# A change to a kernel

A Trainium2 kernel in raw Bass. Each change is traced through the code before it is run; then its result is given, and at the end why.

## The inputs

From the reference program:

~~~python
kernel_name = 'mk_lm_tower_d1_tok_ids512_r4_5c5a82'
~~~

The reference program's inputs, by name, type and shape:

~~~text
x: int32 [16, 512]
L0_tok_W: float32 [128, 50257]
L0_attn_W1: float32 [128, 10]
L0_attn_W2: float32 [10, 128]
L0_ffn_router_w1: float32 [128, 128]
L0_ffn_router_b1: float32 [128]
L0_ffn_router_w2: float32 [8, 128]
L0_ffn_router_b2: float32 [8]
L0_ffn_norm_s_w: float32 [128]
L0_ffn_norm_s_b: float32 [128]
L0_ffn_norm_t_w: float32 [128]
L0_ffn_norm_t_b: float32 [128]
L0_ffn_sp_in_w: float32 [4, 384, 128]
L0_ffn_sp_in_b: float32 [4, 384]
L0_ffn_sp_out_w: float32 [4, 128, 128]
L0_ffn_sp_out_b: float32 [4, 128]
L0_ffn_tq_w: float32 [4, 128, 128]
L0_ffn_tq_b: float32 [4, 128]
L0_ffn_tk_w: float32 [4, 128, 128]
L0_ffn_tk_b: float32 [4, 128]
L0_ffn_tv_w: float32 [4, 128, 128]
L0_ffn_tv_b: float32 [4, 128]
L0_ffn_tp_w: float32 [4, 128, 128]
L0_ffn_tp_b: float32 [4, 128]
L0_ffn_cross_in_w: float32 [384, 128]
L0_ffn_cross_in_b: float32 [384]
L0_ffn_cross_out_w: float32 [128, 128]
L0_ffn_cross_out_b: float32 [128]
L0_ffn_norm_mlp_w: float32 [128]
L0_ffn_norm_mlp_b: float32 [128]
L0_ffn_mlp_w1: float32 [512, 128]
L0_ffn_mlp_b1: float32 [512]
L0_ffn_mlp_w2: float32 [128, 512]
L0_ffn_mlp_b2: float32 [128]
~~~

## The kernel

This version passes the check below. Parts that the changes do not touch are left out, as marked.

~~~python
from contextlib import ExitStack
import concourse.bass as bass
from concourse import mybir
ALU = mybir.AluOpType
ACT = mybir.ActivationFunctionType
AX_X = mybir.AxisListType.X
F32 = mybir.dt.float32
BF16 = mybir.dt.bfloat16
I32 = mybir.dt.int32
U32 = mybir.dt.uint32
P = 128
B, T = 16, 512
NB = T // P
H, HD = 8, 16
K = 4
# ... lines 16 to 22 left out
GQ = H // 4
# ... lines 24 to 36 left out
OUTPUT_AT, KEEP_AT = 29, 31
PROJECT_PARTS, OUTPUT_PARTS = (1, 1, 4), 2
LAG = 8
TILES = H * NB
RL, RC = 3, 3
W_Q, W_K, W_V, W_BQ, W_BK, W_BV = 0, P, 2 * P, 3 * P, 3 * P + 1, 3 * P + 2
# ... lines 43 to 51 stand in the diff
    return not isinstance(b, int) or 0 <= b < B
def desk_count(i):
    n = 3
    for j in range(i):
        n += sum(exists(j + DESK_BATCH[u]) for s in DESK for u in s)
    return n
DESK_FIRST = desk_count(STEADY[0])
DESK_USES = sum(len(s) for s in DESK)
def desk_use(name, b):
    if name[0] in "qkv" and name[1] == "S" and isinstance(b, int) and b == 0:
        return "qkv".index(name[0])
    i = b - DESK_BATCH[name]
    order = [u for s in DESK for u in s]
    at = order.index(name)
    if isinstance(i, int):
        return desk_count(i) + sum(exists(i + DESK_BATCH[u]) for u in order[:at])
    return DESK_FIRST + DESK_USES * (i - STEADY[0]) + at
def unit_no(kind, b):
    if kind == "C":
        return 3 * B - 1 if isinstance(b, int) and b == B - 1 else 3 * b + 4
    if isinstance(b, int) and b == 0:
        return "ST".index(kind)
    return 3 * b - 1 + "ST".index(kind)
def ring_place(kind, b, n, ring):
    steady = {"S": -1, "T": 0, "C": 4}
    u = unit_no(kind, b) if isinstance(b, int) else steady[kind] % 3
    assert 3 * TILES % ring == 0
    return (TILES * u + n) % ring
def at_least(eng, sem, value):
    if not isinstance(value, int) or value > 0:
        eng.wait_ge(sem, value)
def program(nc, x_ids, table, w12, router_w1, router_b1, router_w2, router_b2, norms, s_in, s_out, t_in, t_out,
            c_in, c_out, c_bias, mlp_w1, mlp_b1, mlp_w2, mlp_b2, out):
    out_v = out.rearrange("b (n p) d -> b p n d", p=P)
    with ExitStack() as ctx:
        ident = ctx.enter_context(nc.sbuf_tensor("ident", [P, P], F32))
        low = ctx.enter_context(nc.sbuf_tensor("low", [P, 1], F32))
        high = ctx.enter_context(nc.sbuf_tensor("high", [P, 1], F32))
        eps_t = ctx.enter_context(nc.sbuf_tensor("eps_t", [P, NB], F32))
        minus_half = ctx.enter_context(nc.sbuf_tensor("minus_half", [P, NB], F32))
        norm_cols = ctx.enter_context(nc.sbuf_tensor("norm_cols", [P, 6], F32))
        expert = ctx.enter_context(nc.sbuf_tensor("expert", [1, 2 * B], I32))
        X = ctx.enter_context(nc.sbuf_tensor("X", [P, B * NB, P + 2], F32))
        xhatT = ctx.enter_context(nc.sbuf_tensor("xhatT", [P, B, T], F32))
        psum = ctx.enter_context(nc.psum_tensor("psum", [P, 8, 512], F32))
        scrap = ctx.enter_context(nc.sbuf_tensor("scrap", [1, 1], F32))
        shared = (scrap, ident, low, high, eps_t, minus_half, norm_cols, expert, X, xhatT, psum)
        embed_and_mix(nc, shared, x_ids, table, w12, router_w1, router_b1, router_w2, router_b2, norms, out_v)
        attend(nc, shared, s_in, s_out, t_in, t_out, c_in, c_out, c_bias)
# ... lines 101 to 111 left out
def pair_of(b, odd):
    return b // 2 if isinstance(b, int) else (b - odd) // 2
def settle(nc, scrap):
    nc.vector.memset(scrap[:], 0.0)
def tokens(tile, b, n):
    return tile[:, bass.ds(NB * b + n, 1), 0:P].rearrange("p o d -> p (o d)")
def embed_and_mix(nc, shared, x_ids, table, w12, router_w1, router_b1, router_w2, router_b2, norms, out_v):
    scrap, ident, low, high, eps_t, minus_half, norm_cols, expert, X, xhatT, psum = shared
    with ExitStack() as ctx:
        def sb(name, shape, dt=F32):
            return ctx.enter_context(nc.sbuf_tensor(name, shape, dt))
        def sem(name):
            return ctx.enter_context(nc.semaphore(name))
# ... lines 125 to 203 left out
        with nc.Block() as block:
            @block.sync
            def _(sp):
# ... lines 207 to 213 left out
                def stack(pair):
                    at_least(sp, stacked, 16 * 2 * NPROD * pair)
                    sp.wait_ge(lr_lo, 2 * pair + 2)
                    both = bass.ds(2 * pair, 2)
                    for g in range(NPROD):
                        sp.dma_start(qsd[HD * g:HD * g + HD, both, :], parts[0:HD, Q_PARTS[g], both, :])\
                            .then_inc(stacked, 16)
                        sp.dma_start(ksd[HD * g:HD * g + HD, both, :], parts[32:32 + HD, K_PARTS[g], both, :])\
                            .then_inc(stacked, 16)
# ... lines 223 to 231 left out
                with sp.Fori(0, B) as b:
                    sp.wait_ge(h2_ready, b + 1)
                    sp.dma_start(out_v[bass.ds(b, 1), :, :, :].rearrange("b p n d -> p (b n) d"),
                                 h[:, bass.ds(NB * b, NB), :]).then_inc(h2_saved, 16)
                sp.wait_ge(r_dve, 10)
                sp.dma_start(expert[:], rid_i[:]).then_inc(expert_in, 16)
# ... lines 238 to 240 left out
            def _(pool):
# ... lines 242 to 268 left out
                def root(stats, var, done, number, mv, vare, rstd, used=None):
                    pool.wait_ge(stats, number + 1)
                    at_least(pool, done, number)
                    nc.gpsimd.tensor_tensor(vare[:], mv[:, :, 1], eps_t[:], ALU.add).then_inc(var, 1)
# ... lines 273 to 283 left out
            def _(dve):
# ... lines 285 to 301 left out
                nc.vector.tensor_reduce(high[:], ident[:].rearrange("p (j r) -> p j r", r=32)[:, :, HD:32],
                                        mybir.AxisListType.XY, ALU.add).then_inc(halves, 1)
# ... lines 304 to 319 left out
                def first_norm(b, odd):
# ... lines 321 to 326 left out
                    if exists(b - MAX_LAG):
                        for k in range(2):
                            dve.wait_ge(scored, 2 * (b - MAX_LAG) + k + 1)
                            nc.vector.tensor_reduce(mx[:, bass.ds(NB * (b - MAX_LAG) + 2 * k, 2)],
                                                    psum[:, 2 * k:2 * k + 2, :], AX_X, ALU.max).then_inc(reduced, 1)
# ... lines 332 to 347 left out
                def second_norms(b, odd):
# ... lines 349 to 362 left out
                    if exists(b - 2):
                        dve.wait_ge(rstd3, b - 1)
                        at_least(dve, xh_ready, b - 2)
                        nc.vector.scalar_tensor_tensor(out=shift3[:], in0=mv3[:, :, 0], scalar=-1.0, in1=rstd3_t[:],
                                                       op0=ALU.mult, op1=ALU.mult).then_inc(shift_ready, 1)
# ... lines 368 to 379 left out
                nc.vector.tensor_copy(pooled[:], psum[:, POOLED, 0:B]).then_inc(r_dve, 1)
                dve.wait_ge(r_pe, 2)
                nc.vector.tensor_tensor(rl[:], psum[0:B, 1, 0:2 * K], rb2[:], ALU.add).then_inc(r_dve, 1)
# ... lines 383 to 385 left out
                nc.vector.tensor_scalar(rsc[:, 1:2], rsc[:, 0:1], -1.0, None, ALU.mult).then_inc(r_dve, 1)
# ... lines 387 to 389 left out
                nc.vector.tensor_scalar(rl[:], rex[:], rsc[:, 3:4], None, ALU.mult).then_inc(r_dve, 1)
# ... lines 391 to 403 left out
                nc.vector.tensor_scalar(rid_i[:], rid[:], float(K), float(K - 1), ALU.add, ALU.min).then_inc(r_dve, 1)
            @block.scalar
            def _(act):
                def factors(b, odd):
                    if exists(b):
                        act.wait_ge(stats1, b + 1)
                        at_least(act, rstd1, b)
                        nc.scalar.activation(std[:], mv[:, :, 1], ACT.Sqrt, bias=eps_t[:, 0:1]).then_inc(std1, 1)
                    if exists(b - 1):
                        act.wait_ge(lr_ready, b)
                        nc.scalar.activation(parts[:, 0, bass.ds(b - 1, 1), :].rearrange("p o t -> p (o t)"),
                                             psum[0:64, LR, :], ACT.Copy).then_inc(lr_hi, 1)
# ... lines 416 to 419 left out
                    if exists(b):
                        act.wait_ge(turned1, b + 1)
                        at_least(act, lr_ready, b)
                        nc.scalar.activation(xT[:], psum[:, TURN, :], ACT.Copy).then_inc(xT_ready, 1)
# ... lines 424 to 427 left out
                def soften(b, odd):
                    act.wait_ge(logits_in, b + 1)
                    at_least(act, summed, b - 1)
                    nc.scalar.activation(probs[:, odd, :, :], psum[:, 0:4, :], ACT.Exp, scale=SCALE_D).then_inc(exped, 1)
                def keep(b, odd):
                    act.wait_ge(x_ready, b + 1)
                    act.wait_ge(summed, b + 1)
                    nc.scalar.activation(X[:, bass.ds(NB * b, NB), 0:P], xs[:, odd, :, :], ACT.Copy).then_inc(x_stored, 1)
                    act.wait_ge(turned2, b + 1)
                    nc.scalar.activation(xhatT[:, bass.ds(b, 1), :].rearrange("p o t -> p (o t)"),
                                         psum[:, TURN, :], ACT.Copy).then_inc(xhatT_kept, 1)
                def again(b, odd):
                    act.wait_ge(shift_ready, b + 1)
                    at_least(act, turned2, b)
                    for n in range(NB):
                        last = nc.scalar.activation(xh[:, n, :], xs[:, odd, n, :], ACT.Identity,
                                                    bias=shift3[:, n:n + 1], scale=rstd3_t[:, n:n + 1])
# ... lines 445 to 455 left out
                nc.scalar.activation(rh[:], psum[:, 0, 0:B], ACT.Gelu, bias=rb1[:]).then_inc(r_act, 1)
                act.wait_ge(r_dve, 4)
                nc.scalar.activation(rex[:], rl[:], ACT.Exp, bias=rsc[:, 1:2], accum_out=rsc[:, 2:3]).then_inc(r_act, 1)
            @block.tensor
            def _(pe):
# ... lines 461 to 468 left out
                def factors(b, odd):
                    if isinstance(b, int) and b == HALF_AT:
                        turn_maxima(0)
                    if exists(b - SCORE_LAG):
                        c = b - SCORE_LAG
                        pe.wait_ge(stacked, 16 * 2 * NPROD * (pair_of(c, odd) + 1))
                        for n in range(NB):
                            if n % 2 == 0:
                                at_least(pe, reduced, 2 * c - 1 + n // 2)
                            last = nc.tensor.matmul(
                                psum[:, n, :], qsd[0:RA, bass.ds(c, 1), P * n:P * n + P].rearrange("p o t -> p (o t)"),
                                ksd[0:RA, bass.ds(c, 1), :].rearrange("p o t -> p (o t)"), start=True, stop=True)
                            if n % 2 == 1:
                                last.then_inc(scored, 1)
                    if exists(b):
                        pe.wait_ge(normed1, b + 1)
                        at_least(pe, xT_ready, b)
                        for n in range(NB):
                            last = nc.tensor.transpose(psum[:, TURN, P * n:P * n + P], xs[:, odd, n, :], ident[:])
                        last.then_inc(turned1, 1)
                    if exists(b):
                        pe.wait_ge(xT_ready, b + 1)
                        at_least(pe, lr_rem, b)
                        nc.tensor.matmul(psum[0:64, LR, :], w12_t[:], xT[:], start=True, stop=True).then_inc(lr_ready, 1)
                halves_of_pairs(pe, factors, (SCORE_LAG + 1) // 2 + 1, B // 2, (B + SCORE_LAG + 1) // 2)
                turn_maxima(1)
                def logits(b):
                    at_least(pe, exped, b)
                    for n in range(NB):
                        last = nc.tensor.matmul(
                            psum[:, n, :], ksd[0:RB, bass.ds(b, 1), P * n:P * n + P].rearrange("p o t -> p (o t)"),
                            qsd[0:RB, bass.ds(b, 1), :].rearrange("p o t -> p (o t)"), start=True, stop=True)
                    last.then_inc(logits_in, 1)
                def mix(b, odd):
                    pe.wait_ge(exped, b + 1)
                    at_least(pe, h2_ready, b)
                    for n in range(NB):
                        for s in range(NB):
                            last = nc.tensor.matmul(
                                psum[:, 4 + n // 2, 256 * (n % 2):256 * (n % 2) + P + 1],
                                probs[:, odd, s, P * n:P * n + P],
                                X[:, bass.ds(NB * b + s, 1), 0:P + 1].rearrange("p o d -> p (o d)"),
                                start=(s == 0), stop=(s == NB - 1))
                    last.then_inc(summed, 1)
                def turn(b, odd):
                    pe.wait_ge(x_ready, b + 1)
                    for n in range(NB):
                        last = nc.tensor.matmul(psum[:, POOLED, bass.ds(b, 1)], xs[:, odd, n, :], mean_col[:],
# ... lines 517 to 520 left out
                    for n in range(NB):
                        last = nc.tensor.transpose(psum[:, TURN, P * n:P * n + P], xh[:, n, :], ident[:])
                    last.then_inc(turned2, 1)
                def mix_and_turn(b, odd):
                    if isinstance(b, int) and b == B // 2 - 3:
# ... lines 526 to 539 left out
                nc.tensor.matmul(psum[:, 0, 0:B], rw1[:], pooled[:], start=True, stop=True).then_inc(r_pe, 1)
                pe.wait_ge(r_act, 1)
                nc.tensor.matmul(psum[0:B, 1, 0:2 * K], rh[:], rw2[:], start=True, stop=True).then_inc(r_pe, 1)
def attend(nc, shared, s_in, s_out, t_in, t_out, c_in, c_out, c_bias):
    scrap, ident, low, high, eps_t, minus_half, norm_cols, expert, X, xhatT, psum = shared
    with ExitStack() as ctx:
        def sb(name, shape, dt=F32):
            return ctx.enter_context(nc.sbuf_tensor(name, shape, dt))
        def sem(name):
            return ctx.enter_context(nc.semaphore(name))
        KINDS = "STC"
        ident_bf = sb("ident_bf", [P, P], BF16)
# ... lines 552 to 558 stand in the diff
        va = {k: sb(f"va_{k}", [P, NB, GQ, 4, 32]) for k in KINDS}
        mx = {k: sb(f"mx_{k}", [P, TILES]) for k in KINDS}
        xn = sb("xn", [P, T])
# ... lines 562 to 568 stand in the diff
        parts = [sb(f"parts_{c}", [P, NPART, T], BF16) for c in "qk"]
        ng = sb("ng2", [TILES, P])
        ng_r = sb("ng2_r", [TILES, P])
        ng_p = sb("ng2_p", [TILES, NPART, P], BF16)
        probs = sb("probs2", [P, 2, 4, T])
        u_all = sb("u_all", [P, T])
        s_all = sb("s_all", [P, T])
        u_high = sb("u_high", [P, T])
        s_high = sb("s_high", [P, T])
        s_right = sb("s_right", [P, T])
# ... lines 579 to 589 stand in the diff
        desk_free = sem("desk_free")
        hi_done, rem_done, mid_done, lo_done = (sem(n) for n in ("hi_done", "rem_done", "mid_done", "lo_done"))
        v_ready = {k: sem(f"v_ready_{k}") for k in KINDS}
        stack_in = {k: sem(f"stack_in_{k}") for k in KINDS}
        rows_in = {k: sem(f"rows_in_{k}") for k in KINDS}
        scored = sem("scored2")
# ... lines 596 to 606 left out
        o_ready = sem("o_ready")
        x_biased = sem("x_biased")
        LOGITS, SUMS, DESK_BANK = RL, RL + RC, RL + RC + 1
        desk = psum[:, DESK_BANK, :]
        sums = psum[:, SUMS, :]
        def affine_no(i, slot):
            if isinstance(i, int) and i == B:
                return 3 * (B - 1) + 2
            return 3 * i + 1 + slot if not isinstance(i, int) or i else 1 + slot
        def input_no(name, b):
            if name == "xres":
                return affine_no(b + 1, 0)
            if isinstance(b, int) and b == 0:
                return ("xn", "xt").index(name)
            return affine_no(b - 1, 1 + ("xn", "xt").index(name))
        def units(i, slot):
            return ((("T", i), ("S", i), ("C", i - 2), ("T", i - 1)),
                    (("C", i - 1), ("T", i), ("S", i), ("C", i - 2)),
                    (("S", i + 1), ("C", i - 1), ("T", i), ("S", i)))[slot]
        def before(kind, b):
            if kind == "T":
                return "S", b
            if kind == "C":
                return ("C", b - 1) if isinstance(b, int) and b == B - 1 else ("T", b + 1)
# ... lines 631 to 636 stand in the diff
            for i in range(STEADY[0]):
                for slot in range(3):
                    slot_program(i, slot)
            nc.disable_value_cache = True
            with eng.Fori(STEADY[0], STEADY[1]) as i:
                for slot in range(3):
# ... lines 643 to 647 left out
        with nc.Block() as block:
            @block.sync
            def _(sp):
                def weights(kind, b, tile, packs, done, use):
                    if isinstance(b, int) and b >= B:
                        return
                    if not isinstance(b, int) or b >= 1:
# ... lines 655 to 660 stand in the diff
                            sp.wait_ge(logits_in, TILES * (unit_no(kind, b - 1) + 1))
                        for c, (tile, order) in enumerate(((qs[kind], Q_PARTS), (ks[kind], K_PARTS))):
                            sp.wait_ge(lo_done, 2 * unit_no(kind, b) + c + 1)
                            sp.wait_ge(mid_done, 2 * unit_no(kind, b) + c + 1)
                            for g in range(NPROD):
                                sp.dma_start(tile[HD * g:HD * g + HD, :, :],
                                             parts[c][:, order[g], :]).then_inc(stack_in[kind], 16)
                def slot_program(i, slot):
                    (kn, bn), _, (kb, bb), _ = units(i, slot)
                    if exists(bb):
                        sp.wait_ge(neg_step, 5 * (unit_no(kb, bb) + 1))
                        for k in range(NPART):
                            sp.dma_start(qs[kb][RA + k:RA + k + 1, :, :].rearrange("o h (n t) -> o (h n) t", t=P),
                                         ng_p[:, k, :]).then_inc(rows_in[kb], 16)
                    if slot == 0:
# ... lines 676 to 689 stand in the diff
                def affine(to, b, norm, name):
                    number = input_no(name, b)
                    at_least(pool, affine_done, number)
                    w, s = (norm_cols[:, c:c + 1].broadcast_to([P, T]) for c in (2 * norm, 2 * norm + 1))
                    nc.gpsimd.tensor_tensor(scaled[:], xhatT[:, bass.ds(b, 1), :].rearrange("p o t -> p (o t)"), w,
                                            ALU.mult).then_inc(scaled_in, 1)
                    pool.wait_ge(scaled_in, number + 1)
                    nc.gpsimd.tensor_tensor(to[:], scaled[:], s, ALU.add).then_inc(affine_done, 1)
                def split(kind, b):
                    if not exists(b):
                        return
                    for c in range(2):
                        n = 2 * unit_no(kind, b) + c
# ... lines 703 to 706 left out
                    for c in range(2):
                        pool.wait_ge(mid_done, 2 * unit_no(kind, b) + c + 1)
                        nc.gpsimd.tensor_tensor(parts[c][:, 2, :], rem[c][:], parts[c][:, 1, :], ALU.subtract)\
                            .then_inc(lo_done, 1)
                def slot_program(i, slot):
                    (kn, bn), _, _, (ko, bo) = units(i, slot)
                    split(kn, bn)
                    if exists(bo):
                        u = unit_no(ko, bo)
                        pool.wait_ge(high_out, u + 1)
                        pool.wait_ge(low_out, u + 1)
                        nc.gpsimd.tensor_tensor(s_all[:], s_all[:], s_high[:], ALU.add).then_inc(s_merged, 1)
                        nc.gpsimd.tensor_tensor(u_all[:], u_all[:], u_high[:], ALU.add).then_inc(u_merged, 1)
                    if slot == 0 and exists(i - 1):
                        if not isinstance(i, int) or i >= 2:
                            pool.wait_ge(desk_free, desk_use("oT", i - 2) + 1)
                        affine(xres, i - 1, 1, "xres")
                    if slot == 1 and exists(i - 2):
                        xb = X[:, bass.ds(NB * (i - 2), NB), 0:P]
                        nc.gpsimd.tensor_tensor(xb, xb, ob[:].unsqueeze(1).broadcast_to([P, NB, P]), ALU.add)\
                            .then_inc(x_biased, 1)
                    if exists(bo):
# ... lines 729 to 737 stand in the diff
                    if slot == 2 and exists(i + 1):
                        pool.wait_ge(desk_full, desk_use("vT", i) + 1)
                        affine(xt, i + 1, 1, "xt")
                affine(xn, 0, 0, "xn")
                nc.gpsimd.memset(mask_row[:], 0.0)
                nc.gpsimd.memset(mask_col[:], 0.0)
                for k in KINDS:
                    last = nc.gpsimd.memset(va[k][:], 1.0)
                last.then_inc(ones_in, 1)
                split("S", 0)
# ... lines 748 to 752 left out
                affine(xt, 0, 1, "xt")
                pool.wait_ge(w_fixed, 48)
                whole_loop(pool, slot_program)
            @block.vector
            def _(dve):
                nc.vector.memset(ks["S"][RA:P, :, :], 1.0)
                nc.vector.tensor_copy(ident_bf[:], ident[:])
                def reduce(kind, b, n):
                    u = unit_no(kind, b)
                    dve.wait_ge(scored, TILES * u + n + 1)
                    last_key = P * (n % NB + 1) if kind == "T" else T
                    nc.vector.tensor_reduce(mx[kind][:, n:n + 1], psum[:, ring_place(kind, b, n, RL), 0:last_key], AX_X, ALU.max)\
                        .then_inc(reduced, 1)
                def negate(kind, b):
                    u = unit_no(kind, b)
                    dve.wait_ge(desk_full, desk_use("m" + kind, b) + 1)
                    nc.vector.tensor_scalar(ng[:], desk[0:TILES, 0:P], -1.0, None, ALU.mult).then_inc(desk_free, 1)
                    dve.wait_ge(desk_free, desk_use("m" + kind, b) + 1)
                    if before(kind, b):
                        pk, pb = before(kind, b)
# ... lines 773 to 780 left out
                def values(kind, b):
                    if not exists(b):
                        return
                    dve.wait_ge(desk_full, desk_use("v" + kind, b) + 1)
                    if not isinstance(b, int) or b >= 1:
                        dve.wait_ge(summed, 8 * (unit_no(kind, b - 1) + 1))
                    for g in range(GQ):
                        last = nc.vector.tensor_tensor(
                            va[kind][:, :, g, :, HD * g:HD * g + HD],
                            desk.rearrange("p (n g j d) -> p n g j d", n=NB, g=GQ, j=4)[:, :, g],
                            w_in[kind][:, W_BV + 64 * g:W_BV + 64 * g + 64].rearrange("p (j d) -> p j d", j=4)
                            .unsqueeze(1).broadcast_to([P, NB, 4, HD]), ALU.add)
                        if g == 0:
                            last.then_inc(v_ready[kind], 1)
                        else:
                            last.then_inc(desk_free, 1)
                def swap(kind, b):
                    u = unit_no(kind, b)
# ... lines 799 to 803 left out
                def slot_program(i, slot):
                    (kn, bn), (ka, ba), (kb, bb), (ko, bo) = units(i, slot)
                    for n in range(TILES):
# ... lines 807 to 812 left out
                        if exists(bo):
                            if n == SWAP_AT:
                                swap(ko, bo)
                            if n == KEEP_AT and ko == "T":
                                at = desk_use("oT", bo)
                                dve.wait_ge(desk_full, at + 1)
                                dve.wait_ge(affine_done, input_no("xres", bo) + 1)
                                if not isinstance(bo, int) or bo >= 1:
                                    dve.wait_ge(desk_full, desk_use("vC", bo - 1) + 1)
                                nc.vector.scalar_tensor_tensor(out=t_outT[:], in0=desk, scalar=w_out["T"][:, O_B:O_B + 1],
                                                               in1=xres[:], op0=ALU.add, op1=ALU.add)\
                                    .then_inc(desk_free, 1)
                            if n == KEEP_AT and ko == "C":
                                dve.wait_ge(desk_full, desk_use("oC", bo) + 1)
                                dve.wait_ge(x_biased, bo + 1)
                                xb = X[:, bass.ds(NB * bo, NB), 0:P]
                                nc.vector.tensor_tensor(xb, xb, desk.rearrange("p (n d) -> p n d", n=NB), ALU.add)\
# ... lines 830 to 835 stand in the diff
                last.then_inc(consts, 1)
                whole_loop(dve, slot_program)
            @block.scalar
            def _(act):
                def project(kind, b, c):
                    if not exists(b):
                        return
# ... lines 843 to 849 stand in the diff
                        pk, pb = before(kind, b)
                        act.wait_ge(stack_in[pk], 16 * 2 * NPROD * (pb + 1))
                    nc.scalar.activation(parts[c][:, 0, :], f32[c][:], ACT.Copy).then_inc(hi_done, 1)
                def middle(kind, b, c):
                    if not exists(b):
                        return
                    act.wait_ge(rem_done, 2 * unit_no(kind, b) + c + 1)
                    nc.scalar.activation(parts[c][:, 1, :], rem[c][:], ACT.Copy).then_inc(mid_done, 1)
                def exponential(kind, b, n):
                    u = unit_no(kind, b)
# ... lines 860 to 863 left out
                    nc.scalar.activation(probs[:, n // 4 % 2, n % 4, t0:T], psum[:, LOGITS + ring_place(kind, b, n, RC), t0:T], ACT.Exp,
                                         scale=SCALE).then_inc(exped, 1)
                def second_group(kind, b):
                    u = unit_no(kind, b)
# ... lines 868 to 871 left out
                def reciprocal(kind, b):
                    u = unit_no(kind, b)
# ... lines 874 to 876 left out
                    at_least(act, o_ready, u)
                    nc.scalar.activation(s_recip[:], s_log[:], ACT.Exp, scale=-1.0).then_inc(recip, 1)
                def slot_program(i, slot):
                    (kn, bn), _, (kb, bb), (ko, bo) = units(i, slot)
                    for n in range(TILES):
                        if n == GROUP_2_AT and exists(bo):
                            second_group(ko, bo)
                        if n == RECIP_AT and exists(bo):
                            reciprocal(ko, bo)
# ... lines 886 to 889 left out
                                middle(kn, bn, c)
                        if n == GROUP_1_AT and exists(bb):
                            u = unit_no(kb, bb)
                            act.wait_ge(summed, 8 * u + 4)
                            at_least(act, swapped, u)
# ... lines 895 to 906 stand in the diff
                            exponential(kb, bb, n - LAG)
                nc.scalar.add_instruction(mybir.InstLoadActFuncSet(
                    name=nc.get_next_instruction_name(), engine=mybir.EngineType.Activation, ins=[], outs=[],
                    act_func_set_id=EXP_AND_LN))
                project("S", 0, 0)
                project("S", 0, 1)
                middle("S", 0, 0)
                middle("S", 0, 1)
                whole_loop(act, slot_program)
            @block.tensor
            def _(pe):
# ... lines 918 to 937 stand in the diff
                            last = nc.tensor.matmul(desk[:, P * n:P * n + P], source[:, P * n:P * n + P],
                                                    w_in[kind][:, W_V:W_V + P], start=True, stop=True)
                    if part == PROJECT_PARTS[c] - 1:
                        last.then_inc(desk_full, 1)
                def score(kind, b, n):
                    u = unit_no(kind, b)
# ... lines 944 to 948 left out
                    last = nc.tensor.matmul(psum[:, ring_place(kind, b, n, RL), 0:keys], qs[kind][0:RA, hd, P * tb:P * tb + P],
                                            ks[kind][0:RA, hd, 0:keys], start=True, stop=True)
                    if kind == "T":
                        last = nc.tensor.matmul(psum[:, ring_place(kind, b, n, RL), P * tb:keys], ident_bf[:], mask_row[:],
                                                start=False, stop=True, skip_group_check=True)
                    last.then_inc(scored, 1)
                def logits(kind, b, n):
                    u = unit_no(kind, b)
# ... lines 957 to 960 left out
                    bank = LOGITS + ring_place(kind, b, n, RC)
                    last = nc.tensor.matmul(psum[:, bank, t0:T], ks[kind][0:RB, hd, P * s:P * s + P],
                                            qs[kind][0:RB, hd, t0:T], start=True, stop=True)
                    if kind == "T":
                        last = nc.tensor.matmul(psum[:, bank, t0:t0 + P], ident_bf[:], mask_col[:],
                                                start=False, stop=True, skip_group_check=True)
                    last.then_inc(logits_in, 1)
                def weigh(kind, b, q):
                    u = unit_no(kind, b)
                    g, s = q // NB, q % NB
                    pe.wait_ge(exped, TILES * u + 4 * q + 4)
                    if q == 0:
                        pe.wait_ge(v_ready[kind], b + 1)
                        pe.wait_ge(desk_free, desk_use("v" + kind, b) + 1)
# ... lines 975 to 981 left out
                                                stop=(kind == "T" or s == NB - 1), skip_group_check=(kind == "T"))
                    last.then_inc(summed, 1)
                def output(kind, b, part):
                    u = unit_no(kind, b)
                    if part == 0:
# ... lines 987 to 993 stand in the diff
                        for n in range(width // P * part, width // P * (part + 1)):
                            last = nc.tensor.matmul(desk[:, P * n:P * n + P], oT[:, P * n:P * n + P],
                                                    w_out[kind][:, O_W:O_W + P], start=True, stop=True)
                    else:
                        last = nc.tensor.matmul(desk[:, at], w_out[kind][:, O_W:O_W + P], oT[:, at],
                                                start=True, stop=True)
                    if part == OUTPUT_PARTS - 1:
                        last.then_inc(desk_full, 1)
                def slot_program(i, slot):
                    (kn, bn), (ka, ba), (kb, bb), (ko, bo) = units(i, slot)
                    for n in range(TILES):
                        if exists(ba):
                            score(ka, ba, n)
                        if n == TURN_AT and exists(bb):
                            pe.wait_ge(reduced, TILES * (unit_no(kb, bb) + 1))
                            at_least(pe, desk_free, desk_use("m" + kb, bb))
                            nc.tensor.transpose(desk[0:TILES, 0:P], mx[kb][:], ident[:]).then_inc(desk_full, 1)
# ... lines 1011 to 1013 left out
                        if n < LAG and exists(bo):
                            logits(ko, bo, TILES - LAG + n)
                        if n >= LAG and exists(bb):
                            logits(kb, bb, n - LAG)
                        if n % 4 == WEIGH_AT:
                            q = (n - LAG) // 4 - 1
                            if q < 0 and exists(bo):
# ... lines 1021 to 1027 stand in the diff
                        project("S", 0, c, part)
# ... lines 1029 to 1034 stand in the diff
    with ExitStack() as ctx:
        def sb(name, shape, dt=F32):
            return ctx.enter_context(nc.sbuf_tensor(name, shape, dt))
        def sem(name):
            return ctx.enter_context(nc.semaphore(name))
        w1 = sb("w1", [P, F])
# ... lines 1041 to 1062 left out
        with nc.Block() as block:
            @block.sync
            def _(sp):
                for tile, source in ((w1, mlp_w1), (b1, mlp_b1), (w2, mlp_w2), (b2, mlp_b2)):
                    sp.dma_start(tile[:], source).then_inc(loaded, 16)
                def fetch(b, odd):
                    sp.dma_start(h2[:, odd, :, :], out_v[bass.ds(b, 1), :, :, :].rearrange("b p n d -> p (b n) d"))\
# ... lines 1070 to 1072 left out
                def store(b, odd):
                    sp.wait_ge(y_ready, b + 1)
                    sp.dma_start(out_v[bass.ds(b, 1), :, :, :].rearrange("b p n d -> p (b n) d"), y[:, odd, :, :])\
# ... lines 1076 to 1087 left out
            def _(pool):
                def sequence(b, odd):
                    if exists(b):
                        pool.wait_ge(stats, b + 1)
                        nc.gpsimd.tensor_tensor(vare[:], mv[:, :, 1], eps_t[:], ALU.add).then_inc(var, 1)
                        pool.wait_ge(var, b + 1)
                        nc.gpsimd.tensor_tensor(rstd[:], vare[:], minus_half[:], ALU.pow).then_inc(root, 1)
                    if exists(b - 4):
                        c = b - 4
                        if isinstance(c, int) and c == 0:
# ... lines 1098 to 1100 left out
                        nc.gpsimd.tensor_tensor(base[:], h2[:, odd, :, :], X[:, bass.ds(NB * c, NB), 0:P], ALU.add)\
                            .then_inc(base_a, 1)
                        pool.wait_ge(base_a, c + 1)
                        nc.gpsimd.tensor_tensor(base[:], base[:], b2[:].unsqueeze(1).broadcast_to([P, NB, P]), ALU.add)\
# ... lines 1105 to 1107 left out
            def _(dve):
# ... lines 1109 to 1125 left out
                def finish(b, odd):
# ... lines 1127 to 1129 left out
                    nc.vector.tensor_tensor(y[:, odd, :, :], base[:], psum[:, DOWN[odd], :]
                                            .rearrange("p (n d) -> p n d", n=NB), ALU.add).then_inc(y_ready, 1)
                def scale_shift(b, odd):
                    dve.wait_ge(turned, b + 1)
                    at_least(dve, up_done, F // P * (b - 1))
                    nc.vector.tensor_scalar(hT[:, odd, :], psum[:, TURN[odd], :], norm_cols[:, 4:5], norm_cols[:, 5:6],
                                            ALU.mult, ALU.add).then_inc(hT_ready, 1)
# ... lines 1137 to 1148 left out
            def _(act):
# ... lines 1150 to 1153 left out
                def gelu(b, odd):
                    at_least(act, down_done, b - 1)
                    for f in range(F // P):
                        act.wait_ge(up_done, F // P * b + f + 1)
                        nc.scalar.activation(gT[:, odd, f, :], psum[:, 1 + f, :], ACT.Gelu, bias=b1[:, f:f + 1])\
# ... lines 1159 to 1161 left out
            def _(pe):
                pe.wait_ge(loaded, 64)
                def turn(b, odd):
                    pe.wait_ge(normed, b + 1)
                    at_least(pe, hT_ready, b - 1)
                    for n in range(NB):
                        last = nc.tensor.transpose(psum[:, TURN[odd], P * n:P * n + P], xs[:, odd, n, :], ident[:])
                    last.then_inc(turned, 1)
                def up(b, odd):
                    pe.wait_ge(hT_ready, b + 1)
                    for f in range(F // P):
                        at_least(pe, gelu_done, F // P * (b - 1) + f + 1)
                        nc.tensor.matmul(psum[:, 1 + f, :], w1[:, P * f:P * f + P], hT[:, odd, :], start=True, stop=True)\
                            .then_inc(up_done, 1)
                def down(b, odd):
                    pe.wait_ge(gelu_done, F // P * b + F // P)
                    at_least(pe, y_ready, b - 1)
                    for n in range(NB):
                        for f in range(F // P):
                            last = nc.tensor.matmul(psum[:, DOWN[odd], P * n:P * n + P], gT[:, odd, f, P * n:P * n + P],
# ... lines 1182 to 1191 left out
def kernel(**inputs):
    import numpy as np
    from concourse import bacc
    from concourse.bass_utils import run_bass_kernel_spmd
    a = {k.removeprefix("L0_").removeprefix("ffn_"): np.asarray(v) for k, v in inputs.items()}
    rows = np.arange(P).reshape(GQ, 4, HD).transpose(1, 0, 2).reshape(P)
    mixed = np.arange(P).reshape(H, HD).T.reshape(P)
    def columns(*parts):
        return np.concatenate([p if p.ndim == 2 else p[:, None] for p in parts], axis=1)
    def spread(row):
        return np.broadcast_to(row, (P, P))
    def pack_in(wq, wk, wv, bq, bk, bv):
        return columns(wq[mixed].T, wk[mixed].T, wv.T, bq[mixed], bk[mixed], spread(bv))
    def thirds(w):
        return w[0:P], w[P:2 * P], w[2 * P:3 * P]
    w12 = np.zeros((P, 64), np.float32)
    w12[:, 0:10] = a["attn_W1"]
    w12[:, 32:42] = a["attn_W2"].T
    given = {
        "x_ids": np.asarray(a["x"]).reshape(B * NB, P).T,
        "table": a["tok_W"].T,
        "w12": w12,
        "router_w1": a["router_w1"].T,
        "router_b1": a["router_b1"][:, None],
        "router_w2": a["router_w2"].T,
# ... lines 1217 to 1223 stand in the diff
        "c_in": pack_in(*thirds(a["cross_in_w"]), *thirds(a["cross_in_b"])),
        "c_out": columns(a["cross_out_w"].T[rows], a["cross_out_b"]),
        "c_bias": spread(a["cross_out_b"]),
        "mlp_w1": a["mlp_w1"].T,
        "mlp_b1": a["mlp_b1"].reshape(F // P, P).T,
# ... lines 1229 to 1233 left out
    for name, value in given.items():
        arrays[f"in_{name}"] = np.ascontiguousarray(value)
# ... lines 1236 to 1240 left out
~~~

## The check

Each version is built for the chip and then run in the instruction-level simulator with its race detector on. The run must end, and the outputs must be finite and agree with the reference within bounds. A version can fail by a data race, a semaphore race, a deadlock, NaN or inf, wrong values, a read of memory that it has not written, or a refusal by the build. The simulator fills memory that was never written with NaN and refuses most reads of bytes that still belong to an earlier tile. The race detector takes semaphore waits and drains, with what follows from them, as order. Queue order serves between TensorE's matmuls and transposes, except in the row-tile case below; on another engine it does not order a compute instruction's write after an earlier compute instruction's read, whatever the distance. It also counts as data races, when nothing orders them, two engines on one PSUM bank and 32-partition quadrant, reads included; two matmuls from different row tiles of one tiling mode into one bank and quadrant; and two Pool instructions in which different Q7 cores both read or both write the same 16 partitions, the cores being counted from each operand's start partition. A wait on an engine's compute instruction covers its earlier compute instructions. Most reads of SBUF or PSUM bytes last written under another tensor's name are refused, padding included.

## Change 1, to the kernel above

~~~diff
--- before.py
+++ after.py
@@ -43,9 +43,9 @@
 IN_COLS = W_BV + P
 O_W, O_B = 0, P
 OUT_COLS = P + 1
-DESK = (("mC", "qT", "kT", "vT", "oT"), ("mS", "qC", "kC", "vC", "oC"), ("mT", "qS", "kS", "vS", "oS"))
+DESK = (("mC", "qT", "kT", "vT", "oT"), ("mS", "qC", "kC", "vC", "oC"), ("mT", "qS", "kS", "vS"))
 DESK_BATCH = {"mC": -2, "qT": 0, "kT": 0, "vT": 0, "oT": -1, "mS": 0, "qC": -1, "kC": -1, "vC": -1, "oC": -2,
-              "mT": 0, "qS": 1, "kS": 1, "vS": 1, "oS": 0}
+              "mT": 0, "qS": 1, "kS": 1, "vS": 1}
 STEADY = (2, B - 1)
 LAST = B + 2
 def exists(b):
@@ -552,7 +552,10 @@
         mask_row = sb("mask_row", [P, P], BF16)
         mask_col = sb("mask_col", [P, P], BF16)
         w_in = {k: sb(f"w_in_{k}", [P, IN_COLS]) for k in KINDS}
-        w_out = {k: sb(f"w_out_{k}", [P, OUT_COLS]) for k in KINDS}
+        w_out = {k: sb(f"w_out_{k}", [P, OUT_COLS]) for k in "TC"}
+        s_outs = sb("s_outs", [P, K, OUT_COLS])
+        folds = sb("folds", [P, K, OUT_COLS])
+        w_fold = sb("w_fold", [P, OUT_COLS])
         ob = sb("ob", [P, P])
         qs = {k: sb(f"qs_{k}", [P, H, T], BF16) for k in KINDS}
         ks = {k: sb(f"ks_{k}", [P, H, T], BF16) for k in KINDS}
@@ -562,7 +565,6 @@
         xt = sb("xt", [P, T])
         scaled = sb("scaled", [P, T])
         xres = sb("xres", [P, T])
-        s_outT = sb("s_outT", [P, T])
         t_outT = sb("t_outT", [P, T])
         f32 = [sb(f"f32_{c}", [P, T]) for c in "qk"]
         rem = [sb(f"rem_{c}", [P, T]) for c in "qk"]
@@ -579,11 +581,13 @@
         s_log = sb("s_log", [P, T])
         s_recip = sb("s_recip", [P, T])
         oT = sb("oT", [P, T])
+        oT_S = sb("oT_S", [P, T])
         consts = sem("consts2")
         ones_in = sem("ones_in")
         w_fixed = sem("w_fixed")
         win_in = {k: sem(f"win_in_{k}") for k in "ST"}
-        wout_in = {k: sem(f"wout_in_{k}") for k in "ST"}
+        wout_in = sem("wout_in")
+        s_outs_in, folded, fold_kept, fold_in = sem("s_outs_in"), sem("folded"), sem("fold_kept"), sem("fold_in")
         scaled_in = sem("scaled_in")
         affine_done = sem("affine_done")
         desk_full = sem("desk_full")
@@ -631,6 +635,12 @@
             if isinstance(b, int) and b < 2:
                 return ("T", 0) if b else None
             return "C", b - 2
+        def before_in_oT(kind, b):
+            if kind == "C":
+                return ("T", b + 1) if not isinstance(b, int) or b < B - 1 else ("C", b - 1)
+            if isinstance(b, int) and b < 2:
+                return ("T", 0) if b else None
+            return "C", b - 2
         def first_key(kind, tile):
             return P * (tile // 4 % NB) if kind == "T" else 0
         def whole_loop(eng, slot_program):
@@ -655,6 +665,13 @@
                         sp.wait_ge(desk_free, desk_use(use, b - 1) + 1)
                     e = sp.value_load(expert[0:1, bass.ds(2 * b + "ST".index(kind), 1)], min_val=0, max_val=K - 1)
                     sp.dma_start(tile[:], packs[bass.ds(e, 1), :, :].rearrange("o p n -> p (o n)")).then_inc(done, 16)
+                def fold(b):
+                    if isinstance(b, int) and b >= B:
+                        return
+                    if not isinstance(b, int) or b >= 1:
+                        sp.wait_ge(desk_free, desk_use("qC", b - 1) + 1)
+                    e = sp.value_load(expert[0:1, bass.ds(2 * b, 1)], min_val=0, max_val=K - 1)
+                    sp.dma_start(w_fold[:], folds[:, bass.ds(e, 1), :].rearrange("p o n -> p (o n)")).then_inc(fold_in, 16)
                 def stack(kind, b):
                     if exists(b):
                         if not isinstance(b, int) or b >= 1:
@@ -676,14 +693,16 @@
                         weights("S", i + 1, w_in["S"], s_in, win_in["S"], "vS")
                     if slot == 1:
                         weights("T", i + 1, w_in["T"], t_in, win_in["T"], "vT")
-                        weights("S", i, w_out["S"], s_out, wout_in["S"], "oS")
-                        weights("T", i, w_out["T"], t_out, wout_in["T"], "oT")
+                        weights("T", i, w_out["T"], t_out, wout_in, "oT")
+                        fold(i)
                     stack(kn, bn)
                 weights("S", 0, w_in["S"], s_in, win_in["S"], "vS")
                 weights("T", 0, w_in["T"], t_in, win_in["T"], "vT")
                 for tile, source in ((w_in["C"], c_in), (w_out["C"], c_out), (ob, c_bias)):
                     sp.dma_start(tile[:], source).then_inc(w_fixed, 16)
+                sp.dma_start(s_outs[:], s_out.rearrange("k p n -> p k n")).then_inc(s_outs_in, 16)
                 stack("S", 0)
+                sp.wait_ge(fold_kept, 2)
                 whole_loop(sp, slot_program)
             @block.gpsimd
             def _(pool):
@@ -729,9 +748,13 @@
                         u = unit_no(ko, bo)
                         pool.wait_ge(recip, u + 1)
                         pool.wait_ge(u_merged, u + 1)
-                        at_least(pool, desk_full, (desk_use("o" + before(ko, bo)[0], before(ko, bo)[1]) + 1)
-                                 if before(ko, bo) else 0)
-                        nc.gpsimd.tensor_tensor(oT[:], u_all[:], s_recip[:], ALU.mult).then_inc(o_ready, 1)
+                        if ko == "S":
+                            if not isinstance(bo, int) or bo >= 1:
+                                pool.wait_ge(desk_full, desk_use("qC", bo - 1) + 1)
+                        elif before_in_oT(ko, bo):
+                            pool.wait_ge(desk_full, desk_use("o" + before_in_oT(ko, bo)[0], before_in_oT(ko, bo)[1]) + 1)
+                        nc.gpsimd.tensor_tensor((oT_S if ko == "S" else oT)[:], u_all[:], s_recip[:], ALU.mult)\
+                            .then_inc(o_ready, 1)
                     if slot == 1 and exists(i + 1):
                         pool.wait_ge(desk_full, desk_use("vS", i) + 1)
                         affine(xn, i + 1, 0, "xn")
@@ -830,6 +853,12 @@
                                     .then_inc(desk_free, 1)
                 dve.wait_ge(ones_in, 1)
                 values("S", 0)
+                dve.wait_ge(folded, 1)
+                nc.vector.tensor_copy(folds[:, :, 0:P], psum[:, LOGITS, :].rearrange("p (k n) -> p k n", k=K))\
+                    .then_inc(fold_kept, 1)
+                dve.wait_ge(w_fixed, 48)
+                nc.vector.tensor_scalar(folds[:, :, P], psum[:, LOGITS + 1, 0:K], w_in["C"][:, W_BQ:W_BQ + 1], None, ALU.add)\
+                    .then_inc(fold_kept, 1)
                 for k in KINDS:
                     if k != "S":
                         last = nc.vector.memset(ks[k][RA:P, :, :], 1.0)
@@ -843,7 +872,8 @@
                     n = 2 * unit_no(kind, b) + c
                     act.wait_ge(desk_full, desk_use("qk"[c] + kind, b) + 1)
                     at_least(act, rem_done, n - 1)
-                    nc.scalar.activation(f32[c][:], desk, ACT.Identity, bias=w_in[kind][:, W_BQ + c:W_BQ + c + 1])\
+                    shift = w_fold[:, P:P + 1] if kind == "C" and c == 0 else w_in[kind][:, W_BQ + c:W_BQ + c + 1]
+                    nc.scalar.activation(f32[c][:], desk, ACT.Identity, bias=shift)\
                         .then_inc(desk_free, 1)
                     act.wait_ge(desk_free, desk_use("qk"[c] + kind, b) + 1)
                     if before(kind, b):
@@ -895,12 +925,6 @@
                             nc.scalar.activation(s_all[:], sums, ACT.Copy, scale=high[:])
                             at_least(act, o_ready, u)
                             nc.scalar.activation(u_all[:], sums, ACT.Copy, scale=low[:]).then_inc(low_out, 1)
-                        if n == KEEP_AT and ko == "S" and exists(bo):
-                            act.wait_ge(desk_full, desk_use("oS", bo) + 1)
-                            if not isinstance(bo, int) or bo >= 1:
-                                act.wait_ge(desk_full, desk_use("qC", bo - 1) + 1)
-                            nc.scalar.activation(s_outT[:], desk, ACT.Identity, bias=w_out["S"][:, O_B:O_B + 1])\
-                                .then_inc(desk_free, 1)
                         if n < LAG and exists(bo):
                             exponential(ko, bo, TILES - LAG + n)
                         if n >= LAG and exists(bb):
@@ -918,20 +942,24 @@
                 def project(kind, b, c, part):
                     if not exists(b):
                         return
-                    source = {"S": xn, "T": xt, "C": t_outT if c else s_outT}[kind]
+                    source = {"S": xn, "T": xt, "C": t_outT if c else oT_S}[kind]
+                    weight = w_fold if kind == "C" and c == 0 else w_in[kind]
                     use = desk_use("qkv"[c] + kind, b)
                     if part == 0:
                         at_least(pe, desk_free, use)
                         if kind == "C":
-                            s_use, t_use = desk_use("oS", b) + 1, desk_use("oT", b) + 1
-                            pe.wait_ge(desk_free, t_use if c else s_use)
+                            if c == 0:
+                                pe.wait_ge(fold_in, 16 * b + 16)
+                                pe.wait_ge(o_ready, unit_no("S", b) + 1)
+                            else:
+                                pe.wait_ge(desk_free, desk_use("oT", b) + 1)
                         elif c == 0:
                             pe.wait_ge(win_in[kind], 16 * b + 16)
                             pe.wait_ge(affine_done, input_no({"S": "xn", "T": "xt"}[kind], b) + 1)
                     width = T // PROJECT_PARTS[c]
                     at = slice(width * part, width * part + width)
                     if c < 2:
-                        last = nc.tensor.matmul(desk[:, at], w_in[kind][:, P * c:P * c + P], source[:, at],
+                        last = nc.tensor.matmul(desk[:, at], weight[:, P * c:P * c + P], source[:, at],
                                                 start=True, stop=True)
                     else:
                         for n in range(width // P * part, width // P * (part + 1)):
@@ -987,7 +1015,7 @@
                         pe.wait_ge(o_ready, u + 1)
                         pe.wait_ge(desk_free, desk_use("o" + kind, b))
                         if kind != "C":
-                            pe.wait_ge(wout_in[kind], 16 * b + 16)
+                            pe.wait_ge(wout_in, 16 * b + 16)
                     width = T // OUTPUT_PARTS
                     at = slice(width * part, width * part + width)
                     if kind == "C":
@@ -1021,7 +1049,7 @@
                                 weigh(ko, bo, q + 8)
                             if q >= 0 and exists(bb):
                                 weigh(kb, bb, q)
-                        if 0 <= n - OUTPUT_AT < OUTPUT_PARTS and exists(bo):
+                        if 0 <= n - OUTPUT_AT < OUTPUT_PARTS and exists(bo) and ko != "S":
                             output(ko, bo, n - OUTPUT_AT)
                 for c in range(3):
                     for part in range(PROJECT_PARTS[c]):
@@ -1029,6 +1057,15 @@
                 pe.wait_ge(ones_in, 1)
                 pe.wait_ge(consts, 3)
                 pe.wait_ge(w_fixed, 48)
+                pe.wait_ge(s_outs_in, 16)
+                for e in range(K):
+                    nc.tensor.matmul(psum[:, LOGITS, P * e:P * e + P], s_outs[:, e, 0:P], w_in["C"][:, W_Q:W_Q + P],
+                                     start=True, stop=True)
+                for e in range(K):
+                    last = nc.tensor.matmul(psum[:, LOGITS + 1, e:e + 1], w_in["C"][:, W_Q:W_Q + P], s_outs[:, e, P:P + 1],
+                                            start=True, stop=True)
+                last.then_inc(folded, 1)
+                pe.wait_ge(fold_kept, 2)
                 whole_loop(pe, slot_program)
 def feed_forward(nc, shared, mlp_w1, mlp_b1, mlp_w2, mlp_b2, out_v):
     scrap, ident, low, high, eps_t, minus_half, norm_cols, expert, X, xhatT, psum = shared
@@ -1217,7 +1254,7 @@
         "router_b2": np.broadcast_to(a["router_b2"], (B, 2 * K)),
         "norms": columns(a["norm_s_w"], a["norm_s_b"], a["norm_t_w"], a["norm_t_b"], a["norm_mlp_w"], a["norm_mlp_b"]),
         "s_in": np.stack([pack_in(*thirds(a["sp_in_w"][k]), *thirds(a["sp_in_b"][k])) for k in range(K)]),
-        "s_out": np.stack([columns(a["sp_out_w"][k].T[rows], a["sp_out_b"][k]) for k in range(K)]),
+        "s_out": np.stack([columns(a["sp_out_w"][k][:, rows], a["sp_out_b"][k]) for k in range(K)]),
         "t_in": np.stack([pack_in(a["tq_w"][k], a["tk_w"][k], a["tv_w"][k], a["tq_b"][k], a["tk_b"][k], a["tv_b"][k])
                           for k in range(K)]),
         "t_out": np.stack([columns(a["tp_w"][k].T[rows], a["tp_b"][k]) for k in range(K)]),
~~~

### Trace

1. The diff, hunk by hunk.
   - `DESK`/`DESK_BATCH`: `oS` goes, so a trip has 14 uses of desk bank 7 rather than 15.
   - Tiles: `w_out` only for T and C; new `s_outs`, `folds`, `w_fold`, `oT_S`; `s_outT` goes.
   - Semaphores: `wout_in` becomes single; `s_outs_in`, `folded`, `fold_kept`, `fold_in` are new.
   - `before_in_oT` is new.
   - SP: `fold(b)`, calls in slot 1, the load of `s_outs`, a wait on `fold_kept`.
   - Pool: writes `oT_S` or `oT`, with changed waits.
   - DVE: before the `ks` memsets, waits on `folded`, two copies out of banks 3 and 4.
   - ACT: bias from `w_fold` for qC; the `s_outT` activation goes.
   - PE: qC uses `w_fold` and `oT_S`; output skips S; eight fold matmuls are added in the prologue.
   - Host: `s_out` packed as `[:, rows]` untransposed.

2. Algebra. The old path was q = Wq.T (Wo.T o + bo) + bq, with `w_out` holding `sp_out_w.T[rows]`, [in, out]. The new `s_outs[:, e, 0:P]` is [out, in]; as lhsT against `w_in["C"][:, W_Q:W_Q + P]` it gives [in, out] @ Wq, the right lhsT for qC. The bias matmul gives Wq.T bo, and DVE adds column `W_BQ`. The values agree.

3. Banks. `LOGITS` = RL = 3. Four outputs at 128e fill columns 0..511 of bank 3; the bias goes to bank 4, columns 0..3. Each matmul is its own start/stop group, so cleared bits harm nothing, as the PSUM page of the Trainium skill has `first_mm` clear bits and not data. PE waits for `fold_kept` 2 before `whole_loop`, so bank 3 is not overwritten under the DVE read.

4. Desk numbering. Trip 1 uses qT, kT, vT, oT0, mS, qC0, kC0, vC0, mT, qS, kS, vS: 12. In steady trips all 14 exist. PE issues them in the list's order, and S no longer calls `output`. Each remaining use has one `desk_full` and one `desk_free`. Consistent.

5. `oT` reuse. Unit order without S is T0, T1, C0, T2, C1, ... T(B-1), C(B-2), C(B-1). `before_in_oT` follows it. Does the first steady trip break it? At i = 2, T has b = 1 as an expression, so the predecessor is C(-1), giving DESK_FIRST + 14*(-1) + 9 + 1 = DESK_FIRST - 4. The last four uses of trip 1 are mT, qS, kS, vS, so this value means vC0 is done, later than oT0's reads. Stricter, and reachable.

6. `oT_S` reuse. S(b) waits for `desk_full` at qC(b-1)+1, the PE's read of it. qC(i-1) is in slot 1 of trip i, S(i) is written in slot 2. PE waits for `o_ready` at unit_no("S", b)+1. Closed both ways.

7. `w_fold`. `fold(b)` waits for `desk_free` at qC(b-1)+1, incremented by the ACT instruction that reads the bias; ACT had waited for the PE's matmul. PE waits for `fold_in` 16b+16. At most one fold DMA is in flight, as the next one waits behind a qC that needed the previous one. The first read of `folds` on SP is behind `fold_kept` 2. Ordered.

8. The prologue on each engine, beginning with DVE. Its last lines before `whole_loop` are `dve.wait_ge(ones_in, 1)`, `values("S", 0)`, then the new `dve.wait_ge(folded, 1)`, the copy, `dve.wait_ge(w_fixed, 48)`, the tensor_scalar, and only then the memsets of `ks["T"]` and `ks["C"]` with `last.then_inc(consts, 1)`. So DVE's increment of `consts` now stands behind `folded`.

9. The prologue on PE. After the three S projections come `pe.wait_ge(ones_in, 1)`, `pe.wait_ge(consts, 3)`, `pe.wait_ge(w_fixed, 48)`, the new `pe.wait_ge(s_outs_in, 16)`, the eight matmuls, and `last.then_inc(folded, 1)`. So `folded` stands behind `consts` at 3.

10. Can `consts` reach 3 without DVE? The only printed increment is DVE's. The others are in the unprinted Pool lines 748 to 752, after the memsets of `mask_row` and `mask_col`; five lines there have room for the two mask constructions, one increment each. Two from Pool plus one from DVE make 3. If Pool alone gave 3, the total would be 4 and the wait could be met by different increments, which the passing version could not afford in a check that counts semaphore races. DVE's increment is therefore needed.

11. Run of it. `ones_in` = 1, the S projections finish, ACT and DVE drain desk uses 0..2. `consts` stops at 2. PE stands at `consts` >= 3, DVE at `folded` >= 1 with its increment two instructions and two memsets behind. Neither releases the other. SP passes `stack("S", 0)` and then stands at `fold_kept` 2. Neither ACT nor Pool touches `folded`, and no printed line of theirs raises `consts`. The cycle is closed on every schedule, because an engine cannot pass its own wait.

12. Remaining places. `wout_in` is raised only by T's loads, 16 per batch, and PE's output for T waits for 16b+16. The pointer scalar `w_in["C"][:, W_BQ:W_BQ + 1]` is fp32 in SBUF with one PSUM tensor input, which VectorE takes. The DVE writes to `folds` are in SBUF. No fault there.

13. Weighing. The folding, buffers and loop waits hold. The prologue has a cycle between PE's wait for `consts` 3 and DVE's wait for `folded` 1, met before the main loop starts. The only reserve is the unprinted Pool increments. The forecast is a deadlock.

Verdict before the run: it deadlocks (chance of passing: 4 in 100).

### Result

The version deadlocked.

~~~text
DeadlockException: Deadlock detected!
simulate(): machine quiescent with 17 timeline(s) still parked — deadlock:
  core 0 I-2434: parked on SemWait { wait: SyncWait { sync_type: semaphore, id: 158, ant_name: Some("fold_kept"), wait_mode: sem_ge_imm, wait_value: Some(2), wait_reg: None }, receive_overhead_ns: 0 }
  core 0 I-3119: parked on SemWait { wait: SyncWait { sync_type: semaphore, id: 164, ant_name: Some("hi_done"), wait_mode: sem_ge_imm, wait_value: Some(3), wait_reg: None }, receive_overhead_ns: 8 }
  core 0 I-3701: parked on SemWait { wait: SyncWait { sync_type: semaphore, id: 157, ant_name: Some("folded"), wait_mode: sem_ge_imm, wait_value: Some(1), wait_reg: None }, receive_overhead_ns: 7 }
[cut]
~~~

## Trying a fix

Steps 8 to 11 found it. The message's wait on `folded` for 1 is DVE's, and `fold_kept` for 2 likely SP's; PE's `consts` line would be in the cut part. The `ks` memsets need nothing folded, so DVE's increment goes back ahead, as before the change.

~~~diff
--- before.py
+++ after.py
@@ -854,4 +854,8 @@
                 dve.wait_ge(ones_in, 1)
                 values("S", 0)
+                for k in KINDS:
+                    if k != "S":
+                        last = nc.vector.memset(ks[k][RA:P, :, :], 1.0)
+                last.then_inc(consts, 1)
                 dve.wait_ge(folded, 1)
                 nc.vector.tensor_copy(folds[:, :, 0:P], psum[:, LOGITS, :].rearrange("p (k n) -> p k n", k=K))\
@@ -860,8 +864,4 @@
                 nc.vector.tensor_scalar(folds[:, :, P], psum[:, LOGITS + 1, 0:K], w_in["C"][:, W_BQ:W_BQ + 1], None, ALU.add)\
                     .then_inc(fold_kept, 1)
-                for k in KINDS:
-                    if k != "S":
-                        last = nc.vector.memset(ks[k][RA:P, :, :], 1.0)
-                last.then_inc(consts, 1)
                 whole_loop(dve, slot_program)
             @block.scalar
~~~

DVE now raises `consts` before it waits for `folded`, so PE can pass 3, run the eight fold matmuls and release DVE, which raises `fold_kept` to 2 for PE and SP. No count or tile size changes. The risk is a fault in the main loop that the deadlock hid, in the reuse of `oT_S`, `oT` or `w_fold`, or in the folded values. The waits there were counted and hold, so a pass is likely. Chance of passing: 89 in 100.

The patched version passed the check.

The run confirms that the cycle is gone, and shows no further fault in the check; the patched version was not run on a chip. The patch cures the fault: it moves DVE's memsets and their increment of `consts` ahead of the wait, adds no wait and gives up nothing of the change. Moving `pe.wait_ge(consts, 3)` below the fold matmuls, which read neither the masks nor `ks`, is another place to mend; it was not run. The wait on `fold_kept` is SP's: only SP and PE have one, and PE would have had to raise `folded`, on which DVE is still parked, before it reached its own.

## Why change 1 failed

The rule that decides comes from the code: an engine cannot reach an increment placed behind its own unmet wait. Before the change DVE went from `values("S", 0)` straight to the `ks` memsets, and its waits up to there did not depend on PE passing the wait on `consts`. A chip would hang too (not run); the Trainium skill's page on debugging hangs names unsatisfiable semaphore waits as a cause.

The trace in hindsight. The forecast was right, by the right cause. Steps 8, 9 and 11 decide the case and hold.

Step 10 rested on left-out Pool lines: two `consts` increments there are a guess. The result settles what matters, since moving only DVE's memsets with their increment lets the run pass, so PE did need it. The patched version's pass also bears out steps 2 to 7 and 12 within the check: fold algebra, bank 3 and 4 use, desk numbering, reuse of `oT`, `oT_S` and `w_fold`. No run tested those hunks alone.

To carry over. When a new wait is inserted, list which existing increments of that engine now stand behind it, and check that the engine that is to meet the wait needs none of them, directly or through a third engine, before it gives its signal.
